# A change to a kernel

A Trainium2 kernel in Tile. Each change is traced through the code before it is run; then its result is given, and at the end why.

## The kernel

This version passes the check below. Parts that the changes do not touch are left out, as marked.

~~~python
import math
from contextlib import ExitStack
import numpy as np
import concourse.bass as bass
import concourse.tile as tile
from concourse import bass_isa, mybir
from concourse._compat import with_exitstack
from concourse.masks import make_identity
F32 = mybir.dt.float32
BF16 = mybir.dt.bfloat16
F16 = mybir.dt.float16
F32R = mybir.dt.float32r
# ... lines 13 to 15 left out
PSUM = bass.MemoryType.PSUM
P = 128
T, B, N, D, H = 4, 8, 512, 512, 8
DH = D // H
NC = N // P
SQ = 32
G = 4
PAIR = B // G
EPS = 1e-5
MAX_Q = 127.0
ROUND = 12582912.0
K1, R1 = 13, 6
PH, NV = 4, D // 4
W1_IN, W1_OUT = 28, 16
W1_N = N // W1_OUT
X1_R, X1_U = N + 2 * R1, (D + 2 * R1) // PH
SHIFTS = 4
# ... lines 33 to 62 stand in the diff
    slide = np.zeros((K1, PH, W1_IN + W1_OUT - 1, PH), np.float32)
    for d in range(K1):
        slide[d, np.arange(PH), W1_OUT - 1 + d, np.arange(PH)] = 1
    eye = np.zeros((P // PH, PH, SHIFTS, W1_OUT, PH), np.float32)
# ... lines 67 to 79 stand in the diff
    x_in = i["x"]
    x1d = [[tc.dram_tile([X1_R, PH * X1_U], F32, name=f"x1_{t}_{b}") for b in range(B)] for t in range(T)]
    x2d = [tc.dram_tile([N * B, D], F32, name=f"x2_{t}") for t in range(T)]
    const = ctx.enter_context(tc.tile_pool(name="const", bufs=1))
    small = ctx.enter_context(tc.tile_pool(name="small", bufs=2))
    n_c = i["c128"].shape[1] - SHIFTS * M1
    c128 = const.tile([P, n_c], F32, name="c128")
    nc.gpsimd.dma_start(c128, i["c128"][:, :n_c])
    at = 0
    def part(n):
# ... lines 90 to 97 stand in the diff
    avg = const.tile([P, P], F32, name="avg")
    nc.vector.memset(avg, 1.0 / n_half)
    avg_quarter = const.tile([P, P], F32, name="avg_quarter")
    nc.vector.memset(avg_quarter, 0.5 / n_half)
    avg_same = const.tile([P, P], F32, name="avg_same")
    neg_half = const.tile([P, 4 * G], F32, name="neg_half")
    nc.vector.memset(neg_half, -0.5)
    def group_steps(stats, n_groups, n, mask, weights, psum, name, n_each=D // 2, bufs=2):
        mean, m2 = stats[:, :, :, 1], stats[:, :, :, 2]
        gs = [P, n_groups]
        buf = small.tile([P, n_groups, n], F32, tag="gbuf", name=f"gbuf_{name}")
        part_sum = small.tile(gs, F32, tag="gsum", name=f"gsum_{name}")
        m = small.tile(gs, F32, tag=f"gmean_{bufs}", name=f"gmean_{name}", bufs=bufs)
        r = small.tile(gs, F32, tag=f"grstd_{bufs}", name=f"grstd_{name}", bufs=bufs)
        masks = mask.unsqueeze(1).to_broadcast([P, n_groups, n]) if mask is not None else None
        def over_partitions(src):
            nc.vector.tensor_reduce(part_sum, src, AX.X, ALU.add)
            yield
            ps = psum.tile(gs, F32, tag="misc", name=f"gps_{name}")
            nc.tensor.matmul(ps, lhsT=weights, rhs=part_sum, start=True, stop=True)
            yield
            return ps
        if mask is None:
            nc.vector.tensor_copy(m, (yield from over_partitions(mean)))
        else:
            nc.vector.tensor_mul(buf, mean, masks)
            nc.vector.tensor_copy(m, (yield from over_partitions(buf)))
        nc.vector.tensor_sub(buf, mean, m.unsqueeze(2).to_broadcast([P, n_groups, n]))
        nc.vector.tensor_mul(buf, buf, buf)
        nc.vector.scalar_tensor_tensor(
            buf, m2, 1.0 / n_each, buf, op0=ALU.mult, op1=ALU.add
        )
        if mask is not None:
            nc.vector.tensor_mul(buf, buf, masks)
        nc.vector.tensor_scalar_add(r, (yield from over_partitions(buf)), EPS)
        nc.gpsimd.tensor_tensor(r, r, neg_half[:, :n_groups], op=ALU.pow)
        return m, r
    def group_stats(*args, **kwargs):
        steps = group_steps(*args, **kwargs)
        while True:
            try:
                next(steps)
            except StopIteration as end:
# ... lines 141 to 147 stand in the diff
        m, r = group_stats(
            st1[g].rearrange("p t b c k (h z) -> p t (b c k h) z", z=3), T, PAIR * NC * 4, None,
            avg_quarter, psum, f"x1_{g}", n_each=D // 4,
        )
        nc.vector.tensor_copy(r1[:, g, :], r)
# ... lines 153 to 158 stand in the diff
        )
    nc.vector.tensor_scalar_mul(avg_same, same, 1.0 / n_half)
# ... lines 161 to 177 stand in the diff
        layer1.group(0)
        for g in range(1, G):
            if g == 1:
                with ExitStack() as behind:
# ... lines 182 to 194 stand in the diff
):
    nc = tc.nc
    half_scale = 0.5 / math.sqrt(D)
    ps_mm = s.enter_context(tc.tile_pool(name="ps_mm", bufs=4, space=PSUM))
    ps_b = s.enter_context(tc.tile_pool(name="ps_b", bufs=2, space=PSUM))
    ps_1 = s.enter_context(tc.tile_pool(name="ps_1", bufs=1, space=PSUM))
    wpool = s.enter_context(tc.tile_pool(name="w0", bufs=1))
    n_x1 = W1_N * X1_U
    wv = shared.tile([P, NC * D], F32, tag="v", name="w_v")
    wkq = shared.tile([P, max(2 * NC * D, n_x1)], F32, tag="kq", name="w_kq")
    wT = {
        n: w.rearrange("p (c d) -> p c d", c=NC)
        for n, w in (("v", wv), ("k", wkq[:, : NC * D]), ("q", wkq[:, NC * D : 2 * NC * D]))
    }
    eye = shared.tile([K1_P, SHIFTS, M1], F32, name="eye")
    c_twice = {n: wpool.tile([P, D], F32, name=f"c2_{n}") for n in "vkp"}
    toep = [wpool.tile([P, H, NC * P + N - P], BF16, name=f"toep_{j}") for j in range(3)]
    wpT = [wpool.tile([P, NC, D], F32R, name=f"wp_{j}") for j in range(2)]
    cols = wpool.tile([P, len(COLS), NC], F32, name="cols")
    a_half = wpool.tile([P, 4, NC], F32, name="a_half")
    c_half = wpool.tile([P, 4, NC], F32, name="c_half")
    xp = s.enter_context(tc.tile_pool(name="x0", bufs=6))
    xqp = s.enter_context(tc.tile_pool(name="xq0", bufs=1))
    small0 = s.enter_context(tc.tile_pool(name="s0", bufs=4))
    x1p = s.enter_context(tc.tile_pool(name="x1p", bufs=2))
    state = s.enter_context(tc.tile_pool(name="state", bufs=1))
    work = s.enter_context(tc.tile_pool(name="work", bufs=1))
    def load_weights(n, engine):
        rows = i[f"wT_{n}"].rearrange("(q c a) e -> q a c e", c=NC, a=SQ)
        for q in range(P // SQ):
            engine.dma_start(wT[n][q * SQ : (q + 1) * SQ], rows[q])
    nc.scalar.dma_start(cols.rearrange("p a b -> p (a b)"), i["cols"])
    bn = cols[:, :16, :].rearrange("p (n s) c -> p n s c", s=4)
    def batch_norms():
        neg_half = wpool.tile([P, 4, NC], F32, name="nh0")
# ... lines 230 to 235 left out
        nc.vector.scalar_tensor_tensor(
            c, bn[:, :3, 2, :], -1.0, a_half[:, :3, :], op0=ALU.mult, op1=ALU.mult
        )
        op = nc.vector.scalar_tensor_tensor(
            c, bn[:, :3, 1, :], 0.5, c, op0=ALU.mult, op1=ALU.add
        )
        return op.ins
    def as_rows_of(cols):
        n = cols.shape[1]
        ps = ps_mm.tile([n, P], F32, tag="mm", name="ps_rows")
        nc.tensor.transpose(ps, cols, ident)
        rows = wpool.tile([4 * NC, P], F32, tag="rows", name="rows", bufs=2)
        nc.scalar.copy(rows[:n], ps)
        return rows[:n]
    def along_free(rows, j):
        n = rows.shape[0]
        ps = ps_mm.tile([P, D], F32, tag="mm", name="ps_free")
        for c in range(NC):
            at = NC * j + c
# ... lines 255 to 261 left out
    def prepare_in(n):
        j = "qkvp".index(n)
        scale = along_free(a_rows, j)
# ... lines 265 to 268 left out
    def split_bias():
        n_e = n_h // 3
        parts = tc.dram_tile([3, H * n_h], BF16, name="bias_parts")
        src = state.tile([3 * H, n_e], F32, tag="h_o", name="bias_table")
        nc.scalar.dma_start(src, bass.AP(i["table"].tensor, 0, [[n_e, 3 * H], [1, n_e]]))
        part = state.tile([3 * H, 3, n_e], BF16, tag="h_p", name="bias_part")
# ... lines 275 to 299 left out
    def prepare_out(wp32):
        gate_scale, gate_shift = cols[:, 16, :], cols[:, 17, :]
        shift = ps_1.tile([P, NC], F32, tag="misc", name="shift")
# ... lines 303 to 315 left out
        scale = work.tile([P, D], F32, tag="v", name="scale_p", bufs=3)
# ... lines 317 to 329 left out
    def load_x(b, t, name):
        got = []
        for c in range(NC):
            xt = xp.tile([P, D], F32, tag="x", name=f"{name}_{b}_{t}_{c}")
# ... lines 334 to 336 left out
    def load_quarters(b, t):
        xt = xqp.tile([P, N // SQ, P], F32, tag="xq", name=f"xq_{b}_{t}")
        rows = x_in[t, b].rearrange("(j s) (q f) -> q s j f", s=SQ, f=P)
# ... lines 340 to 342 left out
    def as_rows(xt):
        flat = xt.rearrange("p j f -> p (j f)")
# ... lines 345 to 372 left out
    def potential(ps, n, c, t):
        before = c_twice[n] if t == 0 else h_of[n][:, c, :]
# ... lines 375 to 395 left out
    def project_in(n, c, xn, got, t):
        ps = ps_mm.tile([P, D], F32, tag="mm", name="ps_in")
        cut = slice(c * P, (c + 1) * P)
        for k in range(NC):
            lhsT, rhs = (wT["q"][:, k, cut], xn[k]) if n == "q" else (xn[k][:, cut], wT[n][:, k, :])
            mm = nc.tensor.matmul(ps, lhsT=lhsT, rhs=rhs, start=k == 0, stop=k == NC - 1)
# ... lines 402 to 410 left out
        kv = ps_1.tile([P, NC, P], F32, tag="misc", name="ps_kv")
# ... lines 412 to 452 left out
    def project_out(so, c, xt, b, t):
        dst = x1d[t][b]
        last = D + 2 * R1 - 1
        ps = ps_mm.tile([P, D], F32, tag="mm", name="ps_out")
# ... lines 457 to 464 left out
        by_phase = xt.rearrange("p (v g) -> p g v", g=PH)
# ... lines 466 to 483 left out
        flat = x1.rearrange("p f u -> p (f u)")
        at = R1 + c * P
# ... lines 486 to 493 left out
    last = len(steps) - 1
    norms, xs, xns = {}, {}, {}
# ... lines 496 to 503 left out
    def transpose(n, k):
        if n <= last:
            b, t = steps[n]
            if k == 0:
                m, r = norms[b // PAIR, t]
                flat = xs[n].rearrange("p j f -> p (j f)")
# ... lines 510 to 513 left out
    def load(n):
        if n <= last:
            xs[n] = load_quarters(*steps[n])
# ... lines 517 to 521 left out
    def start_layer1():
        band = shared.tile([K1_P, W1_OUT, B, SHIFTS, PH], F32, tag="v", name="band1")
# ... lines 524 to 542 left out
    first = []
    h_of = {n: state.tile([P, NC, N], F32, tag=f"h_{n}", name=f"h_{n}") for n in "vkq"}
    for n in range(-1, last + 1):
# ... lines 546 to 564 left out
        for a, name in enumerate("vkq"):
            for c in range(NC):
                if n + 1 <= last:
                    did = project_in(name, c, xns[n + 1], spikes, steps[n + 1][1])
# ... lines 569 to 595 left out
def bands1(tc, i, band1d, w_sum, eye, psum, state):
    nc = tc.nc
    n_s = SHIFTS * PH
    n_w, n_p = K1 + 2 * (PH - 1), K1 * PH
    scratch = state.tile([P, 2 * P + B * n_w + PH * n_p + B], F32, tag="h_p", name="bands1")
    at = 0
    def part(n_part, n):
        nonlocal at
        at += n
        return scratch[:n_part, at - n : at]
    zeros, band = part(K1_P, P), part(n_p, P)
    w1 = part(K1, B * n_w).rearrange("k (c d) -> k c d", c=B)
    c13 = part(K1, PH * n_p).rearrange("k (f j) -> k f j", f=PH)
    rows = part(K1, B)
# ... lines 610 to 613 left out
    taps = w1[:, :, PH - 1 : PH - 1 + K1]
# ... lines 615 to 621 left out
    ps = psum.tile([n_p, P], F32, tag="mm", name="ps_band")
# ... lines 623 to 629 left out
    row = W1_OUT * P
# ... lines 631 to 636 left out
    ps = psum.tile([P, B], F32, tag="mm", name="ps_sum")
    nc.tensor.matmul(ps, lhsT=zeros[:K1, :], rhs=rows, start=True, stop=True)
    nc.vector.tensor_copy(w_sum, ps)
def load_image(nc, xt, src):
    row, n_half = PH * X1_U, W1_N // 2
# ... lines 642 to 649 left out
def image_bands(nc, bt, band, b, r, eye):
    for z in range(SHIFTS):
        split = [x.rearrange("p (r o) -> p r o", o=PH) for x in (bt[:, z, :], eye[:, z, :])]
# ... lines 653 to 655 left out
class Layer1:
    def __init__(
        self, s, tc, x1d, x2d, avg, group_steps, r1, mr1, st2, m2, r2, most, w_sum, head, ps_1, pool
    ):
        nc = tc.nc
        self.__dict__.update(
            nc=nc, x1d=x1d, x2d=x2d, avg=avg, group_steps=group_steps, r1=r1, mr1=mr1, st2=st2, m2=m2,
            r2=r2, most=most, ps_1=ps_1, w_sum=w_sum,
# ... lines 664 to 670 left out
    def image(self, g, b, t, off):
# ... lines 672 to 674 left out
        if (b, t) == (0, 0):
            xt, bt = self.head
        else:
            xt = self.xp.tile([K1_P, W1_N, X1_U], F32, tag="x", name=f"x1_{b}_{t}")
# ... lines 679 to 682 left out
        for a in range(n_half // N_PS1):
            ps = self.ps_c.tile([P, N_PS1 * NV], F32, tag="conv", name="ps_conv1")
            for z in range(SHIFTS):
                for q in range(2):
                    w0 = q * n_half + a * N_PS1
                    mm = nc.tensor.matmul(
# ... lines 689 to 695 left out
            at = b % PAIR
            nc.vector.bn_stats(self.st2[:, t, b, a, :], xo[:, a, :])
            for end, op in ((hi, ALU.max), (lo, ALU.min)):
                args = end[:, t, at, a : a + 1], xo[:, a, :], AX.X, op
                if (b, t, a) == (B - 1, T - 1, n_half // N_PS1 - 1):
                    self.last_ends.append(args)
                else:
                    op = nc.vector.tensor_reduce(*args)
        if (b, t) == (0, 0):
            self.started = mm.ins, op.ins
        dst = self.x2d[t]
        for q in range(2):
            for f in range(PH):
                engine = nc.gpsimd if f % 2 else nc.scalar
                engine.dma_start(
                    bass.AP(
                        dst.tensor, dst.offset + (q * n_half * W1_OUT * B + b) * D + f * NV,
                        [[B * D, W1_OUT], [W1_OUT * B * D, n_half], [1, NV]],
                    ),
                    xo[q * M1 + f : (q + 1) * M1 : PH, :, :].rearrange("p a (w v) -> p (a w) v", v=NV),
                )
    def group(self, g):
        nc = self.nc
        n_a = W1_N // 2 // N_PS1
        self.ends[g] = [
            self.bp.tile([P, T, PAIR, n_a], F32, tag=name, name=f"{name}_{g}") for name in ("hi", "lo")
        ]
        for b in range(g * PAIR, (g + 1) * PAIR):
            off = self.bp.tile([P, T], F32, tag="off", name=f"off_{b}")
            nc.vector.tensor_scalar(
                off, self.mr1[:, g, :], self.w_sum[:, b : b + 1], -1.0, op0=ALU.mult, op1=ALU.mult
            )
            for t in range(T):
                self.image(g, b, t, off)
                if g > 0 and b % PAIR == 0 and t == 0:
                    self.next_norm(g - 1)
    def next_norm(self, g):
        nc = self.nc
        n_a = W1_N // 2 // N_PS1
        steps = self.group_steps(
            self.st2[:, :, g * PAIR : (g + 1) * PAIR].rearrange(
                "p t b k (h z) -> p t (b k h) z", z=3
            ),
            T, PAIR * n_a * 2, None, self.avg, self.ps_1, f"x2_{g}",
        )
        while True:
            try:
                next(steps)
                if g == G - 1 and self.last_ends:
                    nc.vector.tensor_reduce(*self.last_ends.pop(0))
                next(steps)
            except StopIteration as end:
                m, r = end.value
                break
        nc.vector.tensor_copy(self.m2[:, :, g], m)
        nc.vector.tensor_copy(self.r2[:, :, g], r)
        every = [P, T, PAIR * n_a]
        hi, lo = (x.rearrange("p t b a -> p t (b a)") for x in self.ends.pop(g))
        nc.vector.tensor_sub(hi, hi, m.unsqueeze(2).to_broadcast(every))
        nc.vector.tensor_sub(lo, m.unsqueeze(2).to_broadcast(every), lo)
# ... lines 756 to 809 stand in the diff
    nc.vector.tensor_reduce(sw, wall, AX.X, ALU.max, apply_absolute_value=True)
    nc.vector.reciprocal(sw, sw)
    nc.vector.tensor_scalar_mul(sw, sw, MAX_Q)
# ... lines 813 to 859 stand in the diff
    ps_2 = s.enter_context(pool("ps_q", 3, space=PSUM))
    ps_3 = s.enter_context(pool("ps_r", 4, space=PSUM))
    wpool = s.enter_context(pool("w2", 2))
    one = wpool.tile([P, 1], F32, name="most_1")
    nc.vector.tensor_reduce(one, most, AX.X, ALU.max)
    ps = ps_1.tile([1, P], F32, tag="misc", name="ps_most")
    nc.tensor.transpose(ps, one, ident)
    top = wpool.tile([1, 1], F32, name="top")
    nc.vector.tensor_reduce(top, ps, AX.X, ALU.max)
    nc.vector.reciprocal(top, top)
    nc.vector.tensor_scalar_mul(top, top, MAX_Q)
    ones = wpool.tile([1, P], F32, name="ones_1")
    nc.vector.memset(ones, 1.0)
    ps = ps_1.tile([P, 1], F32, tag="misc", name="ps_top")
    nc.tensor.matmul(ps, lhsT=ones, rhs=top, start=True, stop=True)
    sx = wpool.tile([P, 1], F32, name="sx")
    nc.vector.tensor_copy(sx, ps)
    nc.vector.tensor_mul(w["inv"], sx, w["sw"])
    nc.vector.reciprocal(w["inv"], w["inv"])
    for mine, src in ((w["m"], m2), (w["r"], r2)):
        own = wpool.tile([P, T, G], F32, tag="own", name="own")
        nc.vector.tensor_mul(own, src, ind.unsqueeze(1).to_broadcast([P, T, G]))
        nc.vector.tensor_reduce(mine, own, AX.X, ALU.add)
    nc.vector.tensor_scalar_mul(w["r"], w["r"], sx)
# ... lines 884 to 988 stand in the diff
        ks = slice(ks.start, ks.stop, ks.step)
        total, squares = (w["sums"][t % 2][:, j, ks] for j in range(2))
        nc.vector.tensor_scalar_mul(total, total, 1.0 / D)
        for h in range(2):
            nc.vector.tensor_copy(st3[:, ks, 3 * h + 1], total)
        nc.vector.tensor_scalar(total, total, w["m"][:, t : t + 1], None, op0=ALU.subtract)
        nc.vector.tensor_mul(total, total, total)
        nc.vector.scalar_tensor_tensor(
            total, total, -1.0 * D, squares, op0=ALU.mult, op1=ALU.add
        )
        for h in range(2):
            nc.vector.tensor_scalar_mul(st3[:, ks, 3 * h + 2], total, 0.5)
# ... lines 1001 to 1095 stand in the diff
    from concourse.bass_utils import run_bass_kernel_spmd
    a = {k: np.asarray(v) for k, v in inputs.items()}
    c128, c13, c24 = shape_constants()
    taps = (2, 1, 3, 0)
    arrays = {
        "x": a["x"],
        **{f"wT_{n}": a[f"L0_conv_W{n}"].T for n in "qkvp"},
        "cols": np.stack([a[n] for n in COLS]).reshape(len(COLS), NC, P).transpose(2, 0, 1).reshape(P, -1),
        "table": a["L0_conv_bias_table"].T,
        "w1": a["L1_conv_w"][:, 0].transpose(1, 0, 2).reshape(K1, B * K1),
        "w2": a["L2_conv_weight"].transpose(taps).reshape(3 * B, 3 * B),
        "w3": a["L3_conv_weight"].transpose(taps).reshape(3 * B, 3 * B),
        "b2": np.tile(a["L2_conv_bias"], W2_ROWS)[:, None],
        "b3": np.tile(a["L3_conv_bias"], W2_ROWS)[:, None],
        "c128": c128,
        "c13": c13,
        "c24": c24,
    }
    arrays = {k: np.ascontiguousarray(v) for k, v in arrays.items()}
    nc = bacc.Bacc("TRN2", target_bir_lowering=False, num_devices=1)
    aps = {
        k: nc.dram_tensor(f"in_{k}", v.shape, F32, kind="ExternalInput").ap()
        for k, v in arrays.items()
    }
    out = nc.dram_tensor("out_0", (T, B, N, D), F32, kind="ExternalOutput").ap()
    with tile.TileContext(nc) as tc:
        network(tc, aps, out)
    got = run_bass_kernel_spmd(nc, [{f"in_{k}": v for k, v in arrays.items()}], core_ids=[0])
    return got.results[0]["out_0"]
~~~

## The check

Each version is built for the chip and then run in the instruction-level simulator with its race detector on. The run must end, and the outputs must be finite and agree with the reference within bounds. A version can fail by a data race, a semaphore race, a deadlock, NaN or inf, wrong values, a read of memory that it has not written, or a refusal by the build. The simulator fills memory that was never written with NaN and refuses most reads of bytes that still belong to an earlier tile. Tile gives a tile its slot at its first write; tiles of one tag take their slots in the order in which the code first writes them, while other ready work may be reordered; a deadlock over slots is found when the kernel is built. The race detector takes semaphore waits and drains, with what follows from them, as order. Queue order serves between TensorE's matmuls and transposes, except in the row-tile case below; on another engine it does not order a compute instruction's write after an earlier compute instruction's read, whatever the distance. It also counts as data races, when nothing orders them, two engines on one PSUM bank and 32-partition quadrant, reads included; two matmuls from different row tiles of one tiling mode into one bank and quadrant; and two Pool instructions in which different Q7 cores both read or both write the same 16 partitions, the cores being counted from each operand's start partition. A wait on an engine's compute instruction covers its earlier compute instructions. Most reads of SBUF or PSUM bytes last written under another tensor's name are refused, padding included.

## Change 1, to the kernel above

~~~diff
--- before.py
+++ after.py
@@ -33,30 +33,18 @@
 K1_P, M1 = W1_IN * PH, W1_OUT * PH
 N_PS1 = 4
 W2_ROWS = 16
-W_IN, W_STEP, W_ALL = 8, 6, 85
-N_PAIRS = (W_ALL + 3) // 4
-W2_N = 2 * N_PAIRS - 1
-HALF = P // 2
+OCT, QUAD = 8, 4
+HALF, QP = P // 2, P // 4
+W2_N = N // W2_ROWS
+N_PREP = W2_N // 2 + 1
+N_3 = W2_N // 2 + 1
 LAG = 3
-RING = 23 + LAG
-def place(q):
-    p, c = divmod(q, 4)
-    return p, c // 2, (c % 2) ^ (c // 2)
-def windows(k):
-    p, j = divmod(k, 2)
-    every = [(a, 4 * p + 2 * j + (a ^ j)) for a in range(2)]
-    return [(a, q) for a, q in every if q < W_ALL]
-def valid(q):
-    return 0 if q == 0 else 1, W_IN if q == W_ALL - 1 else W_IN - 1
+RING = W2_N + 2 * LAG + 5
 BN = [f"L0_conv_bn{n}_{s}" for n in "qkvp" for s in "gbmv"]
 COLS = BN + ["L0_conv_gate_scale", "L0_conv_gate_shift"]
 def shape_constants():
     p = np.arange(P)
     block = (p[:, None] // DH == p[None, :] // DH).astype(np.float32)
-    mask2 = np.zeros((2, W_IN, B, W2_N, 2), np.float32)
-    for k in range(W2_N):
-        for a, q in windows(k):
-            mask2[a, slice(*valid(q)), :, k] = 1
     group = p % B // PAIR
     ind = (group[:, None] == np.arange(G)).astype(np.float32)
     same = (group[:, None] == group[None, :]).astype(np.float32)
@@ -67,13 +55,19 @@
     for o in range(W1_OUT):
         for f in range(PH):
             eye[o + R1, (f + R1) % PH, (f + R1) // PH, o, f] = 1
-    c128 = np.concatenate(
-        [block, same, ind, mask2.reshape(P, -1), eye.reshape(P, -1)], 1
-    )
-    c24 = np.zeros((3, B, 2 * W_IN + 1, B), np.float32)
-    for dy in range(3):
-        c24[dy, np.arange(B), W_IN - 1 + dy, np.arange(B)] = 1
-    return c128, slide.reshape(K1, -1), c24.reshape(3 * B, -1)
+    inside = (p // B != OCT - 1).astype(np.float32)[:, None]
+    c128 = np.concatenate([block, same, ind, inside, eye.reshape(P, -1)], 1)
+    def rows(n, first_out, slots):
+        into = np.zeros((3, B, 2, n, n, B), np.float32)
+        for o in range(n):
+            for k in range(2):
+                for i, row in enumerate(slots):
+                    dy = row + k * n - (o + first_out) + 1
+                    if 0 <= dy < 3:
+                        into[dy, np.arange(B), k, o, i, np.arange(B)] = 1
+        return into.reshape(3 * B, -1)
+    c24 = np.concatenate([rows(OCT, 0, [*range(OCT - 1), -1]), rows(QUAD, 1, range(QUAD))], 1)
+    return c128, slide.reshape(K1, -1), c24
 @with_exitstack
 def network(ctx: ExitStack, tc: tile.TileContext, i: dict, out: bass.AP):
     nc = tc.nc
@@ -90,8 +84,7 @@
         nonlocal at
         at += n
         return c128[:, at - n : at]
-    block, same, ind = part(P), part(P), part(G)
-    mask2 = part(W2_N * 2)
+    block, same, ind, inside = part(P), part(P), part(G), part(1)
     ident = const.tile([P, P], F32, name="ident")
     make_identity(nc, ident)
     n_half = PAIR * N * 2
@@ -141,7 +134,6 @@
                 return end.value
     r1 = const.tile([P, G, T], F32, name="r1")
     mr1 = const.tile([P, G, T], F32, name="mr1")
-    st1 = [const.tile([P, T, PAIR, NC, 2, 6], F32, name=f"st1_{g}") for g in range(G)]
     band1d = tc.dram_tile([K1_P, W1_OUT * B * SHIFTS * PH], F32, name="band1d")
     w_sum = const.tile([P, B], F32, name="w_sum")
     def norm1(g, psum):
@@ -153,6 +145,7 @@
         nc.vector.tensor_mul(mr1[:, g, :], m, r)
     first = ctx.enter_context(ExitStack())
     shared = first.enter_context(tc.tile_pool(name="shared", bufs=1))
+    st1 = [shared.tile([P, T, PAIR, NC, 2, 6], F32, name=f"st1_{g}") for g in range(G)]
     with ExitStack() as s:
         head = layer0(
             s, tc, i, x_in, x1d, ident, block, avg, group_stats, st1, norm1, band1d, r1, w_sum, shared
@@ -161,17 +154,19 @@
     def pool(name, bufs=1, **where):
         return tc.tile_pool(name=name, bufs=bufs, reuse_waits="tile", **where)
     late = ctx.enter_context(pool("late", side="right"))
-    st2 = late.tile([P, T, B, W1_N // 2 // N_PS1, 6], F32, name="st2")
     m2 = late.tile([P, T, G], F32, name="m2")
     r2 = late.tile([P, T, G], F32, name="r2")
     most = late.tile([P, G], F32, name="most")
     early = {
-        "x": ctx.enter_context(pool("x2", 9, side="right")),
+        "x": ctx.enter_context(pool("x2", 7, side="right")),
         "y": ctx.enter_context(pool("y2", 2, side="right")),
-        "o": ctx.enter_context(pool("o3", 10, side="right")),
+        "o": ctx.enter_context(pool("o3", 6, side="right")),
     }
     with ExitStack() as s:
         ps_1 = s.enter_context(pool("ps_2", space=PSUM))
+        st2 = s.enter_context(pool("st2")).tile(
+            [P, T, B, W1_N // 2 // N_PS1, 6], F32, name="st2"
+        )
         layer1 = Layer1(
             s, tc, x1d, x2d, avg, group_steps, r1, mr1, st2, m2, r2, most, w_sum, head, ps_1, pool
         )
@@ -182,13 +177,13 @@
                     for op in layer1.started:
                         behind.enter_context(tc.issue_after(op))
                     norm1(G - 1, ps_1)
-                    w23 = weights23(tc, i, late, early["y"], ps_1, ident)
+                    w23 = weights23(tc, i, late, early, ps_1, ident, inside)
             layer1.group(g)
         layer1.next_norm(G - 1)
     first.close()
     with ExitStack() as s:
         layers23(
-            s, tc, x2d, out, ident, ind, mask2, avg_same, group_steps, m2, r2, most, w23, early, pool
+            s, tc, x2d, out, ident, ind, avg_same, group_steps, m2, r2, most, w23, early, pool
         )
 def layer0(
     s, tc, i, x_in, x1d, ident, block, avg, group_stats, st1, norm1, band1d, r1, w_sum, shared
@@ -756,54 +751,52 @@
         nc.vector.tensor_tensor(hi, hi, lo, op=ALU.max)
         nc.vector.tensor_mul(hi, hi, r.unsqueeze(2).to_broadcast(every))
         nc.vector.tensor_reduce(self.most[:, g : g + 1], hi, AX.XY, ALU.max)
-def weights23(tc, i, pool, scratch, ps_1, ident):
+def weights23(tc, i, pool, early, ps_1, ident, inside):
     nc = tc.nc
     def col(name, n=1):
         return pool.tile([P, n], F32, name=name)
     n_taps = 3 * B
+    n2, n3 = 2 * OCT * HALF, 2 * QUAD * QP
     w = {}
-    parts = scratch.tile([P, 2, D], F32, tag="y", name="parts")
-    c24 = parts[:n_taps, 0, : i["c24"].shape[1]]
-    nc.scalar.dma_start(c24, i["c24"])
-    w2, w3, below = (parts[:n_taps, 1, j * n_taps : (j + 1) * n_taps] for j in range(3))
+    into = early["x"].tile([P, 2, D], F32, tag="x", name="into2")
+    into2 = into.rearrange("p n d -> p (n d)")[:n_taps, :n2]
+    nc.scalar.dma_start(into2, i["c24"][:, :n2])
+    parts = early["y"].tile([P, 2, D], F32, tag="y", name="parts")
+    into3 = parts[:n_taps, 0, :n3]
+    nc.scalar.dma_start(into3, i["c24"][:, n2 : n2 + n3])
+    w2, w3 = parts[:n_taps, 1, :n_taps], parts[:n_taps, 1, n_taps : 2 * n_taps + B]
     nc.scalar.dma_start(w2, i["w2"])
-    nc.scalar.dma_start(w3, i["w3"])
-    inner = parts[:, 1, P : P + 3 * HALF // 2].bitcast(BF16)
+    nc.scalar.dma_start(w3[:, :n_taps], i["w3"])
+    nc.vector.tensor_copy(w3[:, n_taps:], ident[:n_taps, B : 2 * B])
     w["b2"], b3 = col("b2"), col("b3")
     nc.scalar.dma_start(w["b2"], i["b2"])
     nc.scalar.dma_start(b3, i["b3"])
     w["b23"] = col("b23")
     nc.vector.tensor_add(w["b23"], w["b2"], b3)
-    def banded(taps, band, name, firsts):
-        for b, first in enumerate(firsts):
-            ps = ps_1.tile([P, W_IN, n_taps], F32, tag="misc", name=f"ps_{name}")
-            for row in range(W_IN):
-                at = (W_IN - first - row) * B
-                for a in range(2):
+    def banded(into, taps, n, band, name):
+        size, n_c = n * B, taps.shape[1]
+        for k in range(2):
+            ps = ps_1.tile([P, n, n_c], F32, tag="misc", name=f"ps_{name}")
+            for o in range(n):
+                at = (k * n + o) * size
+                for g in range(P // size):
                     nc.tensor.matmul(
-                        ps[a * HALF : (a + 1) * HALF, row, :], lhsT=c24[:, at : at + HALF],
+                        ps[g * size : (g + 1) * size, o, :], lhsT=into[:, at : at + size],
                         rhs=taps, start=True, stop=True,
                     )
-            for dx in range(3):
+            for x in range(n_c // B):
                 nc.vector.tensor_copy(
-                    band[:, b, dx, :].rearrange("p (r c) -> p r c", c=B),
-                    ps[:, :, dx * B : (dx + 1) * B],
-                )
-        return band
-    band3 = pool.tile([P, 2, 3, HALF], F32, name="band3")
-    w["band3"] = banded(w3, band3, "band3", (-1, 1))
-    w["sum3"] = pool.tile([P, 2, HALF], F32, name="sum3")
+                    band[:, k, x, :].rearrange("p (o c) -> p o c", c=B),
+                    ps[:, :, x * B : (x + 1) * B],
+                )
+    band3 = pool.tile([P, 2, 4, QP], F32, name="band3")
+    banded(into3, w3, QUAD, band3, "band3")
+    w["band3"] = band3[:, :, :3, :]
+    w["sum3"] = pool.tile([P, 2, QP], F32, name="sum3")
     nc.vector.tensor_add(w["sum3"], band3[:, :, 0, :], band3[:, :, 1, :])
     nc.vector.tensor_add(w["sum3"], w["sum3"], band3[:, :, 2, :])
-    w["eye3"] = pool.tile([P, 2, 3, HALF], F32, name="eye3")
-    nc.vector.memset(w["eye3"], 0.0)
-    nc.vector.tensor_add(
-        w["eye3"][:, 0, 1, B:], ident[:, : HALF - B], ident[:, HALF : P - B]
-    )
-    nc.vector.tensor_add(
-        w["eye3"][:, 1, 1, : HALF - B], ident[:, B:HALF], ident[:, HALF + B :]
-    )
-    wall = scratch.tile([P, 2, D], F32, tag="y", name="wall")
+    w["eye3"] = band3[:, :, 3, :]
+    wall = early["y"].tile([P, 2, D], F32, tag="y", name="wall")
     wall = wall.rearrange("p n d -> p (n d)")[:, : n_taps * n_taps]
     nc.scalar.dma_start(wall, bass.AP(i["w2"].tensor, 0, [[0, P], [1, n_taps * n_taps]]))
     w["sw"] = sw = col("sw")
@@ -813,47 +806,20 @@
     nc.vector.tensor_scalar_mul(w2, w2, sw[:n_taps])
     nc.vector.tensor_scalar(w2, w2, MAX_Q, -MAX_Q, op0=ALU.min, op1=ALU.max)
     nc.vector.tensor_scalar(w2, w2, ROUND, ROUND, op0=ALU.add, op1=ALU.subtract)
-    w["band2"] = band2 = pool.tile([P, 2, 3, P], BF16, name="band2")
-    nc.gpsimd.memset(band2, 0.0)
-    inner = banded(w2, inner.rearrange("p (b x m) -> p b x m", b=1, x=3), "inner2", (0,))
-    nc.vector.tensor_copy(below, w2)
-    nc.vector.memset(below[: 2 * B, :], 0.0)
-    ps = ps_1.tile([P, 2, n_taps], F32, tag="misc", name="ps_outer2")
-    for a in range(2):
-        half = slice(a * HALF, (a + 1) * HALF)
-        at = (W_IN - W_STEP) * B
-        nc.tensor.matmul(
-            ps[half, 0, :], lhsT=c24[:B, at : at + HALF], rhs=w2[:B, :], start=True, stop=True
-        )
-        at = (W_STEP + 1) * B
-        nc.tensor.matmul(
-            ps[half, 1, :], lhsT=c24[:, at : at + HALF], rhs=below, start=True, stop=True
-        )
-    for a in range(2):
-        half = slice(a * HALF, (a + 1) * HALF)
-        nc.vector.tensor_copy(
-            band2[half, :, :, half],
-            inner[half, 0, :, :].unsqueeze(1).to_broadcast([HALF, 2, 3, HALF]),
-        )
-        for j in range(2):
-            at = (1 - a) * HALF + (0 if j == a else HALF - B)
-            nc.vector.tensor_copy(
-                band2[half, j, :, at : at + B],
-                ps[half, 0 if j == a else 1, :].rearrange("p (x c) -> p x c", c=B),
-            )
+    w["band2"] = band2 = pool.tile([P, 3, 3, HALF], BF16, name="band2")
+    banded(into2, w2, OCT, band2, "band2")
+    nc.vector.tensor_scalar_mul(band2[:, 2], band2[:, 0], inside)
     w["xq"] = [pool.tile([P, 2, PH + 2, NV], BF16, name=f"xq_{j}") for j in range(3)]
     for xq in w["xq"]:
         nc.gpsimd.memset(xq, 0.0)
     w["st3"] = [pool.tile([P, W2_N, 6], F32, name=f"st3_{j}") for j in range(2)]
-    for st3 in w["st3"]:
-        nc.gpsimd.memset(st3, 0.0)
     w["sums"] = [pool.tile([P, 2, W2_N], F32, name=f"sums_{j}") for j in range(2)]
     w["inv"] = col("inv")
     w["m"], w["r"] = col("m_own", T), col("r_own", T)
     w["mr"] = col("mr_own", T)
     return w
 def layers23(
-    s, tc, x2d, out, ident, ind, mask2, avg_same, group_steps, m2, r2, most, w, early, pool
+    s, tc, x2d, out, ident, ind, avg_same, group_steps, m2, r2, most, w, early, pool
 ):
     nc = tc.nc
     ps_1 = s.enter_context(pool("ps_3", space=PSUM))
@@ -884,105 +850,127 @@
     nc.vector.scalar_tensor_tensor(
         w["mr"], w["m"], -1.0, w["r"], op0=ALU.mult, op1=ALU.mult
     )
-    x3 = s.enter_context(pool("x3")).tile([P, 2 * RING, D + 2], F32, name="x3")
-    def by_phase(x):
-        return x.rearrange("p (g v) -> p g v", g=PH)
-    def tiles(p):
-        return [k for k in (2 * p, 2 * p + 1) if k < W2_N]
-    def slot(t, p):
-        return 2 * ((t * N_PAIRS + p) % RING)
+    x3 = s.enter_context(pool("x3")).tile([P, RING, PH + 2, NV], F32, name="x3")
+    free, slots, edged = list(range(RING)), {}, set()
     ahead, ready = {}, {}
+    def rows_of(t, row, n, n_p):
+        src = x2d[t]
+        return bass.AP(
+            src.tensor, src.offset + row * B * D, [[D, n_p], [W2_ROWS * B * D, n], [1, D]]
+        )
     def load(t, p):
         ahead[t, p] = xt = early["x"].tile([P, 2, D], F32, tag="x", name=f"x2_{t}_{p}")
-        src = x2d[t]
-        first, second = (dict(windows(k)) for k in (2 * p, 2 * p + 1))
-        for a, q in first.items():
-            n = 2 if a in second else 1
-            step = second[a] - q if n == 2 else 1
+        first = 2 * p * W2_ROWS
+        if p == N_PREP - 1:
+            nc.sync.dma_start(xt[HALF - B : HALF, :1, :], rows_of(t, first - 1, 1, B))
+            return
+        if p == 0:
+            nc.gpsimd.memset(xt[QP:HALF, 0, :], 0.0)
+        for a in range(2):
+            end = (a + 1) * HALF
             nc.sync.dma_start(
-                xt[a * HALF : (a + 1) * HALF, :n, :],
-                bass.AP(
-                    src.tensor, src.offset + q * W_STEP * B * D,
-                    [[D, HALF], [step * W_STEP * B * D, n], [1, D]],
-                ),
+                xt[a * HALF : end - B, :, :], rows_of(t, first + a * OCT, 2, HALF - B)
             )
-    def tiles_apart(t, p, n):
-        return [slice(j, j + 1) for j in range(n)] if (t, p) == (0, 0) else [slice(0, n)]
+            j = 1 if p == 0 and a == 0 else 0
+            nc.sync.dma_start(
+                xt[end - B : end, j:, :],
+                rows_of(t, first + a * OCT - 1 + j * W2_ROWS, 2 - j, B),
+            )
+    def part_of(p):
+        return (slice(QP, HALF), slice(0, 1)) if p == N_PREP - 1 else (slice(0, P), slice(0, 2))
+    def tiles_apart(t, p):
+        tiles = part_of(p)[1]
+        return [slice(j, j + 1) for j in range(2)] if (t, p) == (0, 0) else [tiles]
     def normalise(t, p):
-        n, n_p = len(tiles(p)), HALF * len(windows(tiles(p)[-1]))
-        x = ahead.pop((t, p))[:n_p, :n, :]
+        own = part_of(p)[0]
+        x = ahead.pop((t, p))
         y = early["y"].tile([P, 2, D], F32, tag="y", name="y2")
-        for j in tiles_apart(t, p, n):
+        for j in tiles_apart(t, p):
             op = nc.scalar.activation(
-                y[:n_p, j, :], x[:, j, :], AF.Identity, bias=w["mr"][:n_p, t : t + 1],
-                scale=w["r"][:n_p, t : t + 1],
+                y[own, j, :], x[own, j, :], AF.Identity, bias=w["mr"][own, t : t + 1],
+                scale=w["r"][own, t : t + 1],
             )
-        ready[t, p] = x, y[:n_p, :n, :]
+        if p < N_PREP - 1:
+            for a in range(2):
+                end = (a + 1) * HALF
+                nc.scalar.dma_start(
+                    x[end - B : end, :, :],
+                    rows_of(t, 2 * p * W2_ROWS + (a + 1) * OCT - 1, 2, B),
+                )
+        ready[t, p] = x, y
         return op.ins
     def quantise(t, p):
         x, y = ready[t, p]
-        n_p, n, _ = y.shape
-        xq = w["xq"][(t * N_PAIRS + p) % 3][:n_p, :n]
-        for j in tiles_apart(t, p, n):
+        own, n = part_of(p)
+        xq = w["xq"][(t * N_PREP + p) % 3]
+        if p == N_PREP - 1:
+            nc.gpsimd.memset(xq[:QP, 0], 0.0)
+        for j in tiles_apart(t, p):
             op = nc.vector.tensor_scalar(
-                xq[:, j, 1 : PH + 1, :].rearrange("p n g v -> p n (g v)"), y[:, j, :], ROUND, ROUND,
-                op0=ALU.add, op1=ALU.subtract,
+                xq[own, j, 1 : PH + 1, :].rearrange("p n g v -> p n (g v)"), y[own, j, :], ROUND,
+                ROUND, op0=ALU.add, op1=ALU.subtract,
             )
-        nc.gpsimd.tensor_copy(xq[:, :, 0, 1:], xq[:, :, PH, : NV - 1])
-        nc.gpsimd.tensor_copy(xq[:, :, PH + 1, : NV - 1], xq[:, :, 1, 1:])
+        nc.gpsimd.tensor_copy(xq[own, n, 0, 1:], xq[own, n, PH, : NV - 1])
+        nc.gpsimd.tensor_copy(xq[own, n, PH + 1, : NV - 1], xq[own, n, 1, 1:])
         ready[t, p] = x, xq
         return op.ins
     def by_sums(t):
-        return range(0 if t == 0 else 1, W2_N - 1, 1 if t == 0 else 2)
+        return range(0 if t == 0 else 1, W2_N, 1 if t == 0 else 2)
+    open2 = {}
+    def products2(t, k, dx, last):
+        halves = [slice(a * HALF, (a + 1) * HALF) for a in range(2)]
+        ps = open2[k]
+        for a, half in enumerate(halves):
+            kind, j, b = 0, k, a
+            if last:
+                kind, j, b = 1, k + a, 1 - a
+            elif k == 0 and a == 0:
+                kind = 2
+            xq = ready[t, j // 2][1]
+            mm = nc.tensor.matmul(
+                ps[half, :], lhsT=w["band2"][halves[b], kind, dx, :],
+                rhs=xq[halves[b], j % 2, dx : dx + PH, :],
+                start=dx == 0 and not last, stop=dx == 2 and last, skip_group_check=True,
+            )
+        return mm.ins
     def layer2(t, p):
-        ks = tiles(p)
-        n_p = HALF * len(windows(ks[-1]))
-        x, xq = ready.pop((t, p))
-        s0 = slot(t, p)
+        for k in (2 * p, 2 * p + 1) if p < N_PREP - 1 else (W2_N,):
+            if k < W2_N:
+                open2[k] = ps_2.tile([P, D], F32, tag="conv2", name="ps_conv2")
+            for dx in range(3):
+                if k < W2_N:
+                    mm = products2(t, k, dx, False)
+                if k > 0:
+                    mm = products2(t, k - 1, dx, True)
+            if k > 0:
+                evict2(t, k - 1, open2.pop(k - 1))
+        if p > 0:
+            del ready[t, p - 1]
+        if p == N_PREP - 1:
+            del ready[t, p]
+        return mm
+    def evict2(t, k, ps):
+        x = ready[t, k // 2][0][:, k % 2, :]
+        slots[t, k] = free.pop(0)
+        own = x3[:, slots[t, k], :, :]
         st3 = w["st3"][t % 2]
-        for j, k in enumerate(ks):
-            ps = ps_2.tile([P, D], F32, tag="conv2", name="ps_conv2")
-            for dx in range(3):
-                mm = nc.tensor.matmul(
-                    ps[:n_p, :], lhsT=w["band2"][:n_p, j, dx, :n_p],
-                    rhs=xq[:, j, dx : dx + PH, :], start=dx == 0, stop=dx == 2,
-                )
-            own = x3[:n_p, s0 + j, 1 : D + 1]
-            sums = w["sums"][t % 2][:, :, k : k + 1]
-            summed = k in by_sums(t)
-            done["DVE"] = nc.vector.scalar_tensor_tensor(
-                own.rearrange("p (v g) -> p g v", g=PH), by_phase(ps[:n_p, :]), w["inv"][:n_p],
-                by_phase(x[:, j, :]), op0=ALU.mult, op1=ALU.add,
-                accum_out=sums[:, 0, :] if summed else None,
+        inner = own[:, 1 : PH + 1, :].rearrange("p g v -> p (g v)")
+        sums = w["sums"][t % 2][:, :, k : k + 1]
+        summed = k in by_sums(t)
+        done["DVE"] = nc.vector.scalar_tensor_tensor(
+            inner, ps, w["inv"], x, op0=ALU.mult, op1=ALU.add,
+            accum_out=sums[:, 0, :] if summed else None,
+        ).ins
+        if summed:
+            square = wpool.tile([P, D], BF16, tag="square", name="square")
+            done["ACT"] = nc.scalar.activation(
+                square, inner, AF.Square, bias=w["m"][:, t : t + 1], scale=-1.0,
+                accum_out=sums[:, 1, :],
             ).ins
-            if summed:
-                square = wpool.tile([P, D], BF16, tag="square", name="square")
-                done["ACT"] = nc.scalar.activation(
-                    square, own, AF.Square, bias=w["m"][:, t : t + 1], scale=-1.0,
-                    accum_out=sums[:, 1, :],
-                ).ins
-            else:
-                done["DVE"] = nc.vector.bn_stats(st3[:n_p, k, :], own).ins
-        return mm.ins
-    pairs = x3[:, :, 1 : D + 1].rearrange("p (n j) d -> p n j d", j=2)
-    def halos(t, p0, p1):
-        for c in (0, 2):
-            first = max(p0, 1) if c == 0 else p0
-            n = min(p1, (W_ALL - c + 3) // 4) - first
-            _, j, a = place(c)
-            before, j_b, a_b = place(c + 3)
-            for q0, q1, n_q in split(t, first, n, before - 1):
-                here = pairs[a * HALF : (a + 1) * HALF, q0 : q0 + n_q, j, :]
-                there = pairs[a_b * HALF : (a_b + 1) * HALF, q1 : q1 + n_q, j_b, :]
-                end = (W_IN - 1) * B
-                yield here[:B], there[W_STEP * B : (W_STEP + 1) * B]
-                yield there[end : end + B], here[B : 2 * B]
-    def split(t, p, n, back):
-        while n > 0:
-            q0, q1 = slot(t, p) // 2, slot(t, p + back) // 2
-            now = min(n, RING - q0, RING - q1)
-            yield q0, q1, now
-            n, p = n - now, p + now
+        else:
+            done["DVE"] = nc.vector.bn_stats(st3[:, k, :], inner).ins
+        nc.gpsimd.tensor_copy(own[:, 0, 1:], own[:, PH, : NV - 1])
+        nc.gpsimd.tensor_copy(own[:, PH + 1, : NV - 1], own[:, 1, 1:])
     def norm3(t):
         st3 = w["st3"][t % 2]
         ks = by_sums(t)
@@ -1001,95 +989,138 @@
         st3 = st3.rearrange("p k (h z) -> p (k h) z", z=3)
         nc.vector.tensor_scalar_add(st3[:, :, 1], st3[:, :, 1], w["b2"])
         m, r = yield from group_steps(
-            st3.unsqueeze(1), 1, W2_N * 2, mask2, avg_same, ps_1, f"x3_{t}"
+            st3.unsqueeze(1), 1, W2_N * 2, None, avg_same, ps_1, f"x3_{t}"
         )
         zero = wpool.tile([P, 1], F32, tag="zero", name="zero")
         nc.vector.tensor_sub(zero, m, w["b2"])
-        band = wpool.tile([P, 2, 3, HALF], F32, tag="band", name="band_t")
-        nc.vector.scalar_tensor_tensor(
-            band, w["band3"], r, w["eye3"], op0=ALU.mult, op1=ALU.add
-        )
+        band = wpool.tile([P, 2, 3, QP], F32, tag="band", name="band_t")
+        nc.vector.tensor_scalar_mul(band, w["band3"], r)
+        nc.vector.tensor_add(band[:, :, 1, :], band[:, :, 1, :], w["eye3"])
         scaled = wpool.tile([P, 1], F32, tag="scaled", name="scaled")
         nc.vector.tensor_mul(scaled, zero, r)
         yield
+        pad = wpool.tile([P, PH + 2, NV], F32, tag="pad", name="pad")
+        nc.gpsimd.tensor_copy(
+            pad.rearrange("p g v -> p (g v)"), zero.to_broadcast([P, (PH + 2) * NV])
+        )
         ps = ps_1.tile([P, 1], F32, tag="misc", name="ps_const")
-        for a in range(2):
-            half = slice(a * HALF, (a + 1) * HALF)
-            nc.tensor.matmul(
-                ps[half, :], lhsT=w["sum3"][half, a, :], rhs=scaled[half, :], start=True, stop=True
-            )
+        for g in range(P // QP):
+            own = slice(g * QP, (g + 1) * QP)
+            for k in range(2):
+                nc.tensor.matmul(
+                    ps[own, :], lhsT=w["sum3"][own, k, :], rhs=scaled[own, :],
+                    start=k == 0, stop=k == 1,
+                )
         const = wpool.tile([P, 1], F32, tag="const", name="const")
         nc.vector.tensor_sub(const, w["b23"], ps)
-        norms[t] = zero, band, const
+        norms[t] = zero, band, const, pad
         yield
-    def layer3(t, p, zero, band, const):
-        ks = tiles(p)
-        s0 = slot(t, p)
-        n_p = HALF * len(windows(ks[-1]))
-        edge = x3[:n_p, s0 : s0 + len(ks), 0 : D + 2 : D + 1]
-        nc.gpsimd.tensor_copy(edge, zero[:n_p].unsqueeze(2).to_broadcast([n_p, len(ks), 2]))
-        ps = [ps_3.tile([P, D], F32, tag="conv3", name="ps_conv3") for _ in ks]
+    def banks3(i):
+        got, first_low = [], QUAD * (N_3 - 2) + 2
+        if i < N_3 - 1:
+            first = QUAD * (i - 1) + 2
+            got.append([(q, c) for c, q in enumerate(range(first, first + QUAD)) if q >= -1])
+        k = N_3 - 2 + i
+        got.append([(QUAD * k + c, c) for c in range(QUAD) if QUAD * k + c >= first_low])
+        return got
+    def quad_of(t, q):
+        k, g = divmod(q, QUAD)
+        if 0 <= k < W2_N:
+            return x3[g * QP : (g + 1) * QP, slots[t, k]], g
+        return norms[t][3][g * QP : (g + 1) * QP], g
+    def edge(t, i):
+        zero = norms[t][0]
+        for bank in banks3(i):
+            for q, _ in bank:
+                for k in (q // QUAD, (q + 1) // QUAD):
+                    if 0 <= k < W2_N and (t, k) not in edged:
+                        edged.add((t, k))
+                        flat = x3[:, slots[t, k]].rearrange("p g v -> p (g v)")
+                        n = (PH + 2) * NV
+                        nc.gpsimd.tensor_copy(flat[:, 0 : n : n - 1], zero.to_broadcast([P, 2]))
+    open3 = {}
+    def products3(n, dx, last):
+        t, i = divmod(n, N_3)
+        band = norms[t][1]
+        for ps, bank in zip(open3[n], banks3(i)):
+            for q, c in bank:
+                src, g = quad_of(t, q + last)
+                mm = nc.tensor.matmul(
+                    ps[c * QP : (c + 1) * QP, :],
+                    lhsT=band[g * QP : (g + 1) * QP, int(last), dx, :],
+                    rhs=src[:, dx : dx + PH, :],
+                    start=dx == 0 and not last, stop=dx == 2 and last, skip_group_check=True,
+                )
+        return mm.ins
+    def layer3(n):
+        t, i = divmod(n, N_3)
+        if n < T * N_3:
+            if i == 0:
+                edge(t, 0)
+            if i + 1 < N_3:
+                edge(t, i + 1)
+            open3[n] = [
+                ps_3.tile([P, D], F32, tag="conv3", name="ps_conv3") for _ in banks3(i)
+            ]
         for dx in range(3):
-            for j, k in enumerate(ks):
-                for a, q in windows(k):
-                    half = slice(a * HALF, (a + 1) * HALF)
-                    b = 1 if q == W_ALL - 1 else a ^ j
-                    mm = nc.tensor.matmul(
-                        ps[j][b * HALF : (b + 1) * HALF, :], lhsT=band[half, b, dx, :],
-                        rhs=x3[half, s0 + j, dx : dx + D],
-                        start=dx == 0, stop=dx == 2,
-                    )
-        for j, k in enumerate(ks):
-            q = 4 * p + 2 * j
-            used = slice(HALF if q == W_ALL - 1 else 0, P)
+            if n < T * N_3:
+                mm = products3(n, dx, False)
+            if n > 0:
+                mm = products3(n - 1, dx, True)
+        if n > 0:
+            evict3(*divmod(n - 1, N_3), open3.pop(n - 1))
+        return mm
+    def evict3(t, i, banks):
+        const = norms[t][2]
+        for ps, bank in zip(banks, banks3(i)):
             o = early["o"].tile([P, D], F32, tag="o", name="o3")
-            nc.scalar.activation(o[used], ps[j][used], AF.Identity, bias=const[used])
-            row, n = q * W_STEP + 1, 2 * W_STEP
-            at = 2 * B
-            if q == 0:
-                row, n, at = row - 1, n + 1, at - B
-            if q == W_ALL - 1:
-                n, at = W_STEP + 1, HALF
+            begin = bank[0][1] * QP
+            cuts = [(0, P)] if begin == 0 else [(begin, HALF), (HALF, P)] if begin < HALF else [(HALF, P)]
+            for a, b in cuts:
+                nc.scalar.activation(
+                    o[a:b].rearrange("p (v g) -> p v g", g=PH),
+                    ps[a:b].rearrange("p (g v) -> p v g", g=PH), AF.Identity, bias=const[a:b],
+                )
+            row = QUAD * bank[0][0] + 1
+            first = max(row, 0)
+            n = min(QUAD * bank[-1][0] + 1 + QUAD, N) - first
+            at = begin + (first - row) * B
             nc.sync.dma_start(
-                out[t, :, row : row + n, :].rearrange("c r w -> r c w"), o[at : at + n * B, :]
+                out[t, :, first : first + n, :].rearrange("c r w -> r c w"), o[at : at + n * B, :]
             )
-        return mm.ins
-    n_chunk = N_PAIRS // 2
-    copies, at_once = [], 0
-    n_all = T * N_PAIRS
+        middle = N_3 - 2
+        done_with = [middle + i] if i > 0 else []
+        if 0 < i <= middle:
+            done_with.append(i - 1)
+        if i == middle:
+            done_with.append(middle)
+        free.extend(slots.pop((t, k)) for k in done_with)
+    n_all = T * N_PREP
     norms, norm, done, behind = {}, iter(()), {}, ()
-    for n in range(n_all + N_PAIRS + LAG):
+    for n in range(n_all + N_3 + LAG + 1):
         if n < n_all:
             for m in range(6) if n == 0 else [n + 5]:
                 if m < n_all:
-                    load(*divmod(m, N_PAIRS))
+                    load(*divmod(m, N_PREP))
             with ExitStack() as order:
                 for op in done.values():
                     order.enter_context(tc.issue_after(op))
                 for m in range(3) if n == 0 else [n + 2]:
                     if m < n_all:
-                        first = normalise(*divmod(m, N_PAIRS))
+                        first = normalise(*divmod(m, N_PREP))
                 for m in range(2) if n == 0 else [n + 1]:
                     if m < n_all:
-                        then = quantise(*divmod(m, N_PAIRS))
+                        then = quantise(*divmod(m, N_PREP))
             with ExitStack() as order:
                 for op in (first, then, *behind):
                     order.enter_context(tc.issue_after(op))
-                did = layer2(*divmod(n, N_PAIRS))
+                did = layer2(*divmod(n, N_PREP))
         next(norm, None)
-        if n_chunk < n <= n_all + 3 and n % n_chunk == 3:
-            t, p = divmod(n - 3 - n_chunk, N_PAIRS)
-            copies = list(halos(t, p, p + n_chunk))
-            at_once = -(-len(copies) // (n_chunk - 2))
-        for _ in range(min(at_once, len(copies))):
-            engine = nc.sync if n < N_PAIRS else nc.gpsimd
-            engine.dma_start(*copies.pop(0))
-        if n >= N_PAIRS + LAG:
-            t, p = divmod(n - N_PAIRS - LAG, N_PAIRS)
+        if n >= N_3 + LAG:
             with tc.issue_after(did):
-                behind = (layer3(t, p, *norms[t]),)
-        if n < n_all and n % N_PAIRS == N_PAIRS - 1:
-            norm = norm3(n // N_PAIRS)
+                behind = (layer3(n - N_3 - LAG),)
+        if n < n_all and n % N_PREP == N_PREP - 1:
+            norm = norm3(n // N_PREP)
         next(norm, None)
 def kernel(**inputs):
     import concourse.bacc as bacc
~~~

### Trace

1. Hunks in order.
- Constants: OCT=8, QUAD=4, QP=32, W2_N=32, N_PREP=17, N_3=17, RING=43.
- `shape_constants`: `mask2` out, `inside` in; `c24` becomes `rows(8,…)` (1024 columns) plus `rows(4,…)` (256).
- `part`: `inside` takes one column.
- `st1` moves to `shared`; `st2` moves to a pool inside `s`; x2 has 7 slots, o3 has 6.
- `weights23`: `into` (tag x), `parts`, new `banded` on PSUM tag misc, band2 [P,3,3,64], band3 [P,2,4,32]; st3 memsets removed.
- `layers23`: x3 [P,43,6,128], slot list, new load/normalise/quantise, `products2`, `evict2`.
- `norm3`: no mask, `pad`, `ps_const` in four quadrant groups.
- `layer3`: `banks3`, `edge`, `products3`, `evict3`; new main loop.

2. `banded`. For band2: size 64, n_c 24, ps [P,8,24] = 768 bytes; largest `at` is 960, end 1024 = n2. For band3: size 32, n_c 32, ps 512 bytes, end 256 = n3. All lhsT start at partition 0, one row tile. `w3` columns 24:56 are written by the DMA and the `ident` copy. With rows (dy,b), `ident[:24, 8:16]` selects dy=1, the identity tap. band2 kinds 0, 1 come from `banded`, kind 2 from the `inside` multiply.

3. Loads. Partitions 0:56 hold rows first..first+6, 56:64 row first-1; 64:120 rows first+8..14, 120:128 row first+7. For p=0, `memset(xt[QP:HALF, 0, :])` overlaps the DMA on 32:56. Does it zero real data? The memset is traced first, so the write-after-write dependency puts the DMA after it; 56:64 of tile 0 stays zero. Kind 2 zeroes weights for p//8==7, so the normalised zero row is unused.

4. The last load. For p=16, `dma_start(xt[HALF - B : HALF, :1, :], …)` writes partitions 56:64 and returns. `part_of(16)` gives `slice(QP, HALF)`, so `normalise` reads `x[32:64, 0, :]`. Who writes partitions 32:56 of tile `x2_0_16`? The memset sits behind `if p == 0`, after the `return`. No other line writes the tile: the reload in `normalise` is under `p < N_PREP - 1`. With 7 slots of tag x, the allocation order is `into`, x2_0_0, …; x2_0_16 is the 18th tile and takes a slot of an earlier x tile. Partitions 32:56 still hold that tile's rows. The activation, traced at n=14 (m=16), reads bytes last written under another tile's name, which the check refuses. The weights would cancel those rows (kind 1, row=i+8, dy=i+9-o<3 needs i=-1, or i=0 with dy=2 at o=7, whose partitions `memset(xq[:QP, 0])` zeroes), so only the read check sees it. This holds on every schedule.

5. What runs before n=14 in layer 2? `products2`, not last: a=0 row tile 0 into ps[0:64], a=1 row tile 64 into ps[64:128]. Last: a=0 uses `halves[1]` (row tile 64) into ps[0:64] of tile k-1; a=1 uses row tile 0 into ps[64:128]. So bank k, quadrants 0-1, gets matmuls from row tile 0 and then from row tile 64. The Trainium skill, PSUM — Partial Sum Buffer, states that different row tiles may not access one bank at once and software must synchronise them. The check counts such a pair of one tiling mode on one bank and quadrant as a race unless a wait or an explicit drain orders it.

6. Is there a wait between them? Order for p=0: k=0: dx 0..2 into bank A. k=1: dx=0 `products2(t,1,0,False)` into bank B, then `products2(t,0,0,True)` into A. The last A write from row tile 0 is (k=0, dx=2, a=0); the first from row tile 64 is three matmuls later, (a=1, then two into B). Both write ps[0:64] in the same bytes of one tile, a write-after-write on TensorE. Directly between them, these two TensorE writes to one tile get queue order only under Tile. A wait on a TensorE instruction could come indirectly: the B matmuls wait for xq (VectorE and Pool, produced earlier) and for slot B, fresh at k=1. None of these follows from the completion of the k=0 matmuls. `skip_group_check=True` concerns group flags, not order. The tiling mode is the same, K=64, M=64. At n=0, t=0, xq tile 1 is quantised apart, but it does not depend on bank A. The pair is unordered: a data race at the first trip of `layer2`.

7. Later trips behave the same way. k=2 takes bank C; (k=1, dx=2, False) into B is followed by (k=0, dx=2, True) into A, then (k=2, dx=0) into C, then (k=1, dx=0, True) into B. At k=3 the slot wait on bank A follows `evict2` of k=0, which covers matmuls up to (k=0, dx=2, True), so some later pairs are ordered through that wait. The first pair in step 6 has no such cover.

8. Accumulation flags. Bank A: `start` at dx=0 for each half clears only its own two quadrants; five more matmuls add per half. Values are right. `ps_const`: each quadrant g has row tile g only, two matmuls, distinct quadrants, no conflict.

9. Layer 3. `banks3(0)`: first=-2, q=-1,0,1 with c=1,2,3; k=15, first_low=62, q=62,63. q=-1 reads `pad` at g=3 into quadrant 1, then q+1=0 at g=0 into quadrant 1: again two row tiles per bank and quadrant, reached from n=21. ps_3 holds two banks per step with two steps open, 4 slots; step n+1 waits for evict of n-1, traced earlier. PSUM total 1+3+4=8 banks.

10. x3: 43×6×128×4 = 132,096 bytes; x2 28 KiB, y2 8 KiB, o3 12 KiB, pad 6 KiB, square 2 KiB, xq 9 KiB, about 207 KiB with small tiles, under about 208; the old x3 was 52×514×4 = 106,912 with 16 KiB more in early pools. The full sum cannot be formed from printed lines. x slots: at trip n tiles n-1..n+5 are live, 7; load n+5 is traced before `layer2(n)`, and x of n-2 was last read by `evict2` in `layer2(n-1)`, so 7 suffice. Slot list: 32 tiles of t=0 by n=16; at n=17..20 t=1 adds 1+2+2+2=7, 39; n=21 adds 2 (41) and evict i=0 frees none; n=22 adds 2 (43), frees 16 and 0; then two in, two out. RING=43 just holds. `norms[0]`: norm starts at n=16, two `next` per trip; yields number 4+1 before `norms[t]` is set on the sixth call, at n=19, before n=20. Partition ranges 32:64 and 64:128 start on quadrant bounds.

11. Pool pairs. `tensor_copy(xq[own,n,0,1:], xq[own,n,PH,…])` and its neighbour start at the same partition; for p=16 the memset on 0:32 and copies on 32:64 touch different partitions. `edge` writes x3 corners [0,0] and [5,127], bytes the two copies leave out. st3 columns are all written by `bn_stats` or the sums path, except counts, which `group_steps` does not read; lines between are left out.

12. Weighing. Two faults follow from the printed lines: the row-tile pair on one bank and quadrant at n=0 (step 6), and the stale read at n=14 (step 4). The race is met first in the run, provided no semaphore is placed between the two matmuls; if the builder did order them, the stale read would stop the run. A space refusal remains possible but unshown. The forecast is the data race, with the stale read second.

Verdict before the run: it fails with a data race (chance of passing: 3 in 100).

### Result

The version failed with a data race.

~~~text
PsumBankConflict: PSUM bank conflict (core 0): PE WRITE(ps_conv2_16797) and the earlier PE WRITE(ps_conv2_16797) both use PSUM bank 1, partitions 0-31, and nothing orders them: the earlier instruction is PE instruction #11436 and engine PE is only synchronized with PE instructions through #11426. PSUM collision: two Tensor Engine matmuls from different row tiles (stationary operands at SBUF partitions 0 and 64, tiling mode 64x64) write the same PSUM bank quadrant (partitions 0-63 and 0-63) without ordering. The PE array runs different row tiles of one tiling mode concurrently; on trn2 this is NRT error 1004 (PSUM_COLLISION) at 4 or more fp32 columns per matmul and silently wrong sums at 1-2 columns.
Prior Instruction I-16802 :  PE Matmult wait:S[Pool_49]>=1345 out=[dt.float32@ps_conv2_16797_set:[[512, 64], [1, 512]]] in=[dt.bfloat16@xq_0_14919_set+256:[[1536, 64], [1, 512]], dt.bfloat16@band2_14877_set+512:[[576, 64], [1, 64]]] start_tensor_calc=False stop_tensor_calc=False tile_size=(64, 64) tile_position=(0, 0) ldweights=False 
Current Instruction I-16807 :  PE Matmult out=[dt.float32@ps_conv2_16797_set:[[512, 64], [1, 512]]] in=[dt.bfloat16@xq_0_14919_set+98304:[[1536, 64], [1, 512]], dt.bfloat16@band2_14877_set+37056:[[576, 64], [1, 64]]] start_tensor_calc=False stop_tensor_calc=False tile_size=(64, 64) tile_position=(64, 0) ldweights=False 
~~~

## Why change 1 failed

Another version passed the same check. Against the failing version (the hunks that bear on the fault; 2 others are left out):

~~~diff
--- before.py
+++ after.py
@@ -861,11 +861,11 @@
     def load(t, p):
         ahead[t, p] = xt = early["x"].tile([P, 2, D], F32, tag="x", name=f"x2_{t}_{p}")
         first = 2 * p * W2_ROWS
+        if p in (0, N_PREP - 1):
+            nc.gpsimd.memset(xt[QP:HALF, 0, :], 0.0)
         if p == N_PREP - 1:
             nc.sync.dma_start(xt[HALF - B : HALF, :1, :], rows_of(t, first - 1, 1, B))
             return
-        if p == 0:
-            nc.gpsimd.memset(xt[QP:HALF, 0, :], 0.0)
         for a in range(2):
             end = (a + 1) * HALF
             nc.sync.dma_start(
@@ -916,10 +916,14 @@
         return op.ins
     def by_sums(t):
         return range(0 if t == 0 else 1, W2_N, 1 if t == 0 else 2)
-    open2 = {}
-    def products2(t, k, dx, last):
+    def token(size):
+        ps = ps_1.tile([P, 1], F32, tag="misc", name="token")
+        own = w["band2"][:size, 0, 0, :]
+        return nc.tensor.matmul(
+            ps[:size, :], lhsT=own[:, :size], rhs=own[:, :1], start=True, stop=True
+        ).ins
+    def products2(ps, t, k, dx, last):
         halves = [slice(a * HALF, (a + 1) * HALF) for a in range(2)]
-        ps = open2[k]
         for a, half in enumerate(halves):
             kind, j, b = 0, k, a
             if last:
@@ -932,23 +936,27 @@
                 rhs=xq[halves[b], j % 2, dx : dx + PH, :],
                 start=dx == 0 and not last, stop=dx == 2 and last, skip_group_check=True,
             )
-        return mm.ins
+        return mm
+    open2 = {}
     def layer2(t, p):
         for k in (2 * p, 2 * p + 1) if p < N_PREP - 1 else (W2_N,):
             if k < W2_N:
                 open2[k] = ps_2.tile([P, D], F32, tag="conv2", name="ps_conv2")
             for dx in range(3):
                 if k < W2_N:
-                    mm = products2(t, k, dx, False)
+                    mm = products2(open2[k], t, k, dx, False)
                 if k > 0:
-                    mm = products2(t, k - 1, dx, True)
+                    if dx == 0:
+                        token(HALF)
+                    mm = products2(open2[k - 1], t, k - 1, dx, True)
+            token(HALF)
             if k > 0:
                 evict2(t, k - 1, open2.pop(k - 1))
         if p > 0:
             del ready[t, p - 1]
         if p == N_PREP - 1:
             del ready[t, p]
-        return mm
+        return mm.ins
     def evict2(t, k, ps):
         x = ready[t, k // 2][0][:, k % 2, :]
         slots[t, k] = free.pop(0)
@@ -1064,26 +1072,29 @@
             ]
         for dx in range(3):
             if n < T * N_3:
-                mm = products3(n, dx, False)
+                mm = products3(open3[n], n, dx, False)
             if n > 0:
-                mm = products3(n - 1, dx, True)
+                if dx == 0:
+                    token(QP)
+                mm = products3(open3[n - 1], n - 1, dx, True)
+        token(QP)
         if n > 0:
             evict3(*divmod(n - 1, N_3), open3.pop(n - 1))
-        return mm
+        return mm.ins
     def evict3(t, i, banks):
         const = norms[t][2]
-        for ps, bank in zip(banks, banks3(i)):
+        for ps, quads in zip(banks, banks3(i)):
             o = early["o"].tile([P, D], F32, tag="o", name="o3")
-            begin = bank[0][1] * QP
+            begin = quads[0][1] * QP
             cuts = [(0, P)] if begin == 0 else [(begin, HALF), (HALF, P)] if begin < HALF else [(HALF, P)]
             for a, b in cuts:
                 nc.scalar.activation(
                     o[a:b].rearrange("p (v g) -> p v g", g=PH),
                     ps[a:b].rearrange("p (g v) -> p v g", g=PH), AF.Identity, bias=const[a:b],
                 )
-            row = QUAD * bank[0][0] + 1
+            row = QUAD * quads[0][0] + 1
             first = max(row, 0)
-            n = min(QUAD * bank[-1][0] + 1 + QUAD, N) - first
+            n = min(QUAD * quads[-1][0] + 1 + QUAD, N) - first
             at = begin + (first - row) * B
             nc.sync.dma_start(
                 out[t, :, first : first + n, :].rearrange("c r w -> r c w"), o[at : at + n * B, :]
@@ -1097,31 +1108,32 @@
         free.extend(slots.pop((t, k)) for k in done_with)
     n_all = T * N_PREP
     norms, norm, done, behind = {}, iter(()), {}, ()
-    for n in range(n_all + N_3 + LAG + 1):
-        if n < n_all:
-            for m in range(6) if n == 0 else [n + 5]:
-                if m < n_all:
-                    load(*divmod(m, N_PREP))
-            with ExitStack() as order:
-                for op in done.values():
-                    order.enter_context(tc.issue_after(op))
-                for m in range(3) if n == 0 else [n + 2]:
+    with tc.manual_schedule(engines={mybir.EngineType.PE}):
+        for n in range(n_all + N_3 + LAG + 1):
+            if n < n_all:
+                for m in range(6) if n == 0 else [n + 5]:
                     if m < n_all:
-                        first = normalise(*divmod(m, N_PREP))
-                for m in range(2) if n == 0 else [n + 1]:
-                    if m < n_all:
-                        then = quantise(*divmod(m, N_PREP))
-            with ExitStack() as order:
-                for op in (first, then, *behind):
-                    order.enter_context(tc.issue_after(op))
-                did = layer2(*divmod(n, N_PREP))
-        next(norm, None)
-        if n >= N_3 + LAG:
-            with tc.issue_after(did):
-                behind = (layer3(n - N_3 - LAG),)
-        if n < n_all and n % N_PREP == N_PREP - 1:
-            norm = norm3(n // N_PREP)
-        next(norm, None)
+                        load(*divmod(m, N_PREP))
+                with ExitStack() as order:
+                    for op in done.values():
+                        order.enter_context(tc.issue_after(op))
+                    for m in range(3) if n == 0 else [n + 2]:
+                        if m < n_all:
+                            first = normalise(*divmod(m, N_PREP))
+                    for m in range(2) if n == 0 else [n + 1]:
+                        if m < n_all:
+                            then = quantise(*divmod(m, N_PREP))
+                with ExitStack() as order:
+                    for op in (first, then, *behind):
+                        order.enter_context(tc.issue_after(op))
+                    did = layer2(*divmod(n, N_PREP))
+            next(norm, None)
+            if n >= N_3 + LAG:
+                with tc.issue_after(did):
+                    behind = (layer3(n - N_3 - LAG),)
+            if n < n_all and n % N_PREP == N_PREP - 1:
+                norm = norm3(n // N_PREP)
+            next(norm, None)
 def kernel(**inputs):
     import concourse.bacc as bacc
     from concourse.bass_utils import run_bass_kernel_spmd
~~~

In `products2`, the first pass writes `ps[half, :]` from its own half, and the `last` pass sets `kind, j, b = 1, k + a, 1 - a`. Partitions 0-63 of one `ps_conv2` bank are thus written from row tile 0, then from row tile 64.

The offsets name the pair. I-16802 reads band2 +512 = (2×3+2)×64: kind 2, dx=2, k=0. I-16807 reads +37056 = 64×576+192: partition 64, kind 1, dx=0. TensorE was synchronised only through #11426; the earlier write is #11436.

The message and the Trainium skill, PSUM — Partial Sum Buffer, agree on the rule: software must order different row tiles of one tiling mode on one bank and quadrant. At 512 columns an overlap on a chip raises error 1004 (not run). The original layer 2 issued one matmul over both halves.

The repair adds `token(HALF)` after the dx loop and again before the first `last` matmul, `token(QP)` likewise in layer 3, and `tc.manual_schedule` for PE. Tokens share the one slot of tag `misc`, so each likely waits for the previous token's completion, which covers the earlier matmuls. That would be a real cure; the wait is not printed.

The stale read of `xt[QP:HALF, 0, :]` at the last p is also gone: `if p in (0, N_PREP - 1)` now precedes the `return`.

The trace in hindsight. The forecast was right. Steps 5 and 6 decided it and named the very pair that the message reports.

Step 6 miscounts: "three matmuls later" should be four, since three stand between the two in code order (a=1 into A, two into B). The finding is unaffected.

The result settles two doubts of step 12: no semaphore ordered the pair, and the build did not refuse for space. The stale read of step 4 was not reached (not run), though the passing version moves that memset ahead of the `return`. Step 10's space total was an estimate. Step 11 is wrong that lines on the st3 path are left out: `evict2`, `norm3` and `group_steps` are printed in full between the kernel and the diff, and they bear its remark out.

To carry over. When a change splits a matmul accumulation into tiles of fewer than 128 rows, list for each PSUM bank and quadrant the start partition of every `lhsT` that writes it. Wherever that start changes within one tiling mode, find a semaphore wait or an explicit drain that covers the earlier matmul, since TensorE queue order does not serve there.
